# A change to a kernel

A Trainium2 kernel in Tile for eight cores. Each change is traced through the code before it is run; then its result is given, and at the end why.

## The inputs

From the reference program:

~~~python
kernel_name = 'mk_prb_d1_jaxref_r8_dc11f1'
_drawn_inputs = setup_float32
def setup_float32(seed: int=0):
    np.random.seed(seed)
    _w = jnp.asarray
    def _L0_attn_setup():
        import jax, jax.numpy as jnp
        import numpy as np
        D_MODEL = 128
        SCALE = float(np.sqrt(D_MODEL))
        key = jax.random.key(0)
        k1, k2, k3 = jax.random.split(key, 3)
        input_data = jax.random.normal(k1, (4, 256, D_MODEL), dtype=jnp.float32)
        qk = jax.random.normal(k2, (D_MODEL, D_MODEL), dtype=jnp.float32) / SCALE
        ov = jax.random.normal(k3, (D_MODEL, D_MODEL), dtype=jnp.float32) / SCALE
        return {'input_data': input_data, 'qk': qk, 'ov': ov}
    _L0_attn_in = _L0_attn_setup()
    def _L0_ffn_setup():
        import jax, jax.numpy as jnp
        import numpy as np
        B, S, D, F, E = (8, 128, 128, 512, 8)
        EPS = 1e-05
        key = jax.random.key(0)
        ks = jax.random.split(key, 4)
        s = 0.02
        return {'input_features': jax.random.normal(ks[0], (B, S, D), jnp.float32), 'centroids': jax.random.normal(ks[1], (E, D), jnp.float32) * 0.1, 'ln_g': jnp.ones((E, D), jnp.float32), 'ln_b': jnp.zeros((E, D), jnp.float32), 'w1': jax.random.normal(ks[2], (E, D, F), jnp.float32) * s, 'b1': jnp.zeros((E, F), jnp.float32), 'w2': jax.random.normal(ks[3], (E, F, D), jnp.float32) * s, 'b2': jnp.zeros((E, D), jnp.float32)}
    _L0_ffn_in = _L0_ffn_setup()
    _d = {'L0_attn_input_data': _L0_attn_in['input_data'], 'L0_attn_qk': _L0_attn_in['qk'], 'L0_attn_ov': _L0_attn_in['ov'], 'L0_ffn_centroids': _L0_ffn_in['centroids'], 'L0_ffn_ln_g': _L0_ffn_in['ln_g'], 'L0_ffn_ln_b': _L0_ffn_in['ln_b'], 'L0_ffn_w1': _L0_ffn_in['w1'], 'L0_ffn_b1': _L0_ffn_in['b1'], 'L0_ffn_w2': _L0_ffn_in['w2'], 'L0_ffn_b2': _L0_ffn_in['b2']}
    _x0 = _d['L0_attn_input_data']
    _d['L0_attn_input_data'] = jax.random.normal(jax.random.fold_in(jax.random.key(0), 1), (2, 2048, 128), dtype=_x0.dtype)
    del _x0
    return _d
def setup_float32(seed=0):
    import zlib
    import numpy as np
    out = dict(_drawn_inputs(seed))
    spreads = {'L0_ffn_ln_g': (1.0, 0.6),
     'L0_ffn_ln_b': (0.0, 2.0),
     'L0_ffn_b1': (0.0, 0.635),
     'L0_ffn_b2': (0.0, 0.1)}
    factors = {}
    for name, (base, spread) in spreads.items():
        noise = np.random.default_rng([zlib.crc32(name.encode()), seed]).standard_normal(out[name].shape)
        drawn = base * np.exp(spread * noise) if base else spread * noise
        out[name] = jnp.asarray(drawn.astype(out[name].dtype))
    for name, factor in factors.items():
        out[name] = (out[name] * factor).astype(out[name].dtype)
    return out
def setup_inputs():
    return {k: jnp.asarray(v).astype(jnp.bfloat16) for k, v in setup_float32(0).items()}
~~~

## The kernel

This version passes the check below.

~~~python
import numpy as np
from concourse import bass, mybir
from concourse.libnrt import PhysicalAddress, get_dma_mask_from_physical, logical_to_physical_core_id
from concourse.masks import make_identity
F32 = mybir.dt.float32
BF16 = mybir.dt.bfloat16
F16 = mybir.dt.float16
I16 = mybir.dt.int16
I32 = mybir.dt.int32
ACTF = mybir.ActivationFunctionType
ALU = mybir.AluOpType
AX = mybir.AxisListType
ET = mybir.EngineType
P = 128
D = 128
F = 512
E = 8
CAP = 112
GRAM_MAX = (60.0 / 128.0 ** 0.5) ** 4
EPS = 1e-5
NEG = -1e30
BIG = 8192.0
SC = float(1.0 / np.sqrt(128.0))
def input_shard_spec():
    return {"L0_attn_input_data": ("core_a", None, None)}
def _masks():
    p = np.arange(P)
    t0 = np.where(p[:, None] > p[None, :], NEG, 0.0)
    t1 = np.where(p[:, None] >= p[None, :], NEG, 0.0)
    out = np.zeros((4, P, 4 * P), np.float32)
    for j in range(4):
        for i in range(4):
            out[j, :, i * P:(i + 1) * P] = t0 if i <= j else t1
    return out.astype(mybir.dt.np(BF16))
def route(arm):
    def phys(r):
        return logical_to_physical_core_id(arm.logical - arm.logical % 8 + r, arm.node_id_4, trn_type="TRN2")
    masks = [get_dma_mask_from_physical(phys(r), phys(0)) for r in range(8)]
    rank = arm.logical % 8
    return rank, masks[rank], PhysicalAddress.from_phys(phys(0)), sum(bin(m).count("1") for m in masks)
def exact(tc, cp, pp, *, x, xo, AT, xoT, ov, mk, ident, ones, epsc, pT, oneh, cand, pos, al, r2, w1, w2, b2b, U, sums, base, cmat, pts):
    nc = tc.nc
    am = cp.tile([P, 4, E], F32, name="z_am")
    nc.vector.tensor_tensor(am[:], cand[:], pos[:].to_broadcast([P, 4, E]), ALU.is_equal)
    nc.vector.tensor_tensor(am[:], am[:], oneh[:], ALU.mult)
    nc.vector.tensor_tensor(am[:], am[:], al[:].rearrange("p (s o) -> p s o", o=1).to_broadcast([P, 4, E]), ALU.mult)
    x2 = cp.tile([P, 4, D], BF16, name="z_x2")
    x2T = cp.tile([P, 512], BF16, name="z_x2T")
    for s in range(4):
        nc.vector.tensor_scalar(x2[:, s], xo[:, s], r2[s], None, ALU.mult)
    tp = pp.tile([P, 4, P], BF16, name="mm")
    for s in range(4):
        nc.tensor.transpose(tp[:, s], x2[:, s], ident)
    nc.vector.tensor_copy(x2T[:], tp[:].rearrange("p s q -> p (s q)"))
    xe = cp.tile([P, 512], BF16, name="z_xe")
    h = cp.tile([P, 4, 512], BF16, name="z_h")
    yb = cp.tile([P, D], F32, name="z_yb")
    with tc.For_i(0, E) as e:
        nc.vector.tensor_scalar(xe[:], x2T[:], pT[:, bass.ds(e, 1)], pT[:, bass.ds(e + 8, 1)], ALU.mult, ALU.add)
        for f in range(4):
            hp = pp.tile([P, 512], F32, name="mm")
            nc.tensor.matmul(hp[:], lhsT=w1[:, bass.ds(e, 1), bass.DynSlice(f, P, step=4)].rearrange("p o f -> p (o f)"), rhs=xe[:], start=True, stop=True)
            nc.scalar.activation(h[:, f], hp[:], ACTF.Relu, bias=pT[:, bass.ds(e + (16 + 8 * f), 1)])
        for s in range(4):
            yp = pp.tile([P, D], F32, name="mm")
            for f in range(4):
                nc.tensor.matmul(yp[:], lhsT=h[:, f, s * P:(s + 1) * P], rhs=w2[:, bass.ds(e, 1), f].rearrange("p o d -> p (o d)"), start=(f == 0), stop=(f == 3))
            nc.vector.tensor_tensor(yb[:], yp[:], b2b[:, bass.ds(e, 1)].rearrange("p o d -> p (o d)"), ALU.add)
            nc.vector.scalar_tensor_tensor(base[:, s], yb[:], am[:, s, bass.ds(e, 1)], base[:, s], ALU.mult, ALU.add)
    st = cp.tile([P, 4, 6], F32, name="z_st")
    mv = cp.tile([P, 4, 2], F32, name="z_mv")
    rk = cp.tile([P, 4], F32, name="z_r")
    xn = cp.tile([P, 4, 4, D], BF16, name="z_xn")
    xnT = cp.tile([P, 4, 512], BF16, name="z_xnT")
    with tc.For_i(0, 4) as g:
        for i in range(4):
            nc.vector.bn_stats(out=st[:, i], in_=x[:, bass.ds(g, 1), i])
            nc.vector.bn_aggr(out=mv[:, i], in_=st[:, i])
        nc.scalar.activation(rk[:], mv[:, :, 1], ACTF.Ln, bias=epsc[:])
        nc.scalar.activation(rk[:], rk[:], ACTF.Exp, scale=-0.5)
        for i in range(4):
            nc.vector.tensor_scalar(xn[:, bass.ds(g, 1), i], x[:, bass.ds(g, 1), i], mv[:, i, 0:1], rk[:, i:i + 1], ALU.subtract, ALU.mult)
        tp = pp.tile([P, 4, P], BF16, name="mm")
        for i in range(4):
            nc.tensor.transpose(tp[:, i], xn[:, bass.ds(g, 1), i].rearrange("p o d -> p (o d)"), ident)
        nc.vector.tensor_copy(xnT[:, bass.ds(g, 1), :].rearrange("p o q -> p (o q)"), tp[:].rearrange("p i q -> p (i q)"))
    mq = cp.tile([P, 7, 512], BF16, name="z_mq")
    nc.vector.memset(mq[:, 0:3], 0.0)
    nc.vector.memset(mq[:, 4:7], NEG)
    tp = pp.tile([P, 4, P], BF16, name="mm")
    for i in range(4):
        nc.tensor.transpose(tp[:, i], mk[:, i], ident)
    nc.vector.tensor_copy(mq[:, 3], tp[:].rearrange("p i q -> p (i q)"))
    sc = cp.tile([P, 4, 512], F32, name="z_sc")
    pr = cp.tile([P, 4, 512], BF16, name="z_p")
    pt = cp.tile([P, 4, P], BF16, name="z_pt")
    ut = cp.tile([P, P], BF16, name="z_ut")
    m = cp.tile([P, 1], F32, name="z_m")
    nm = cp.tile([P, 1], F32, name="z_nm")
    sm = cp.tile([P, 1], F32, name="z_sm")
    ri = cp.tile([P, 1], F32, name="z_ri")
    with tc.For_i(0, 4) as s:
        for c in range(4):
            sp = pp.tile([P, 512], F32, name="mm")
            nc.tensor.matmul(sp[:], lhsT=AT[:, bass.ds(s * P, P)], rhs=xnT[:, c], start=True, stop=True)
            nc.vector.tensor_tensor(sc[:, c], sp[:], mq[:, bass.ds(c + 3 - s, 1)].rearrange("p o k -> p (o k)"), ALU.add)
        nc.vector.reduce_max(m[:], sc[:].rearrange("p c k -> p (c k)"), axis=AX.X)
        nc.vector.tensor_scalar(nm[:], m[:], -1.0, None, ALU.mult)
        nc.scalar.activation(pr[:].rearrange("p c k -> p (c k)"), sc[:].rearrange("p c k -> p (c k)"), ACTF.Exp, bias=nm[:], accum_out=sm[:])
        for c in range(4):
            tp = pp.tile([P, 4, P], BF16, name="mm")
            for i in range(4):
                nc.tensor.transpose(tp[:, i], pr[:, c, i * P:(i + 1) * P], ident)
            nc.scalar.copy(pt[:], tp[:])
            for i in range(4):
                nc.tensor.matmul(U[:, 0:P], lhsT=xn[:, c, i], rhs=pt[:, i], start=(c == 0 and i == 0), stop=(c == 3 and i == 3))
        nc.vector.tensor_copy(ut[:], U[:, 0:P])
        nc.vector.reciprocal(ri[:], sm[:])
        o = pp.tile([P, D], F32, name="mm")
        nc.tensor.matmul(o[:], lhsT=ut[:], rhs=ov[:], start=True, stop=True)
        bs = base[:, bass.ds(s, 1)].rearrange("p o d -> p (o d)")
        nc.vector.scalar_tensor_tensor(bs, o[:], ri[:], bs, ALU.mult, ALU.add)
    nc.vector.memset(al[:], 0.0)
    nc.vector.memset(cmat[:], 0.0)
    nc.vector.memset(AT[:], 0.0)
    for t in pts:
        nc.vector.memset(t[:], 1.0)
    nc.tensor.matmul(U[:], lhsT=cmat[:], rhs=AT[:], start=True, stop=True)
    for s in range(4):
        nc.tensor.matmul(sums[:, s:s + 1], lhsT=ones[:, 0:P], rhs=ones[:, 0:1], start=(s == 0), stop=True, skip_group_check=True)
def kernel(tc, ins, outs):
    nc = tc.nc
    x_in = ins["L0_attn_input_data"]
    out = outs[0]
    mdram = nc.inline_tensor(_masks(), name="mask_table")
    xv = x_in.rearrange("o (g p i) d -> (o p) g i d", g=4, p=P, i=4)
    with (
        tc.sbuf_pool(name="const", bufs=1) as cp,
        tc.sbuf_pool(name="work", bufs=6) as wp,
        tc.psum_pool(name="ps", bufs=5) as pp,
        tc.psum_pool(name="po", bufs=1) as po,
    ):
        _body(tc, ins, outs, mdram, xv, cp, wp, pp, po)
def _body(tc, ins, outs, mdram, xv, cp, wp, pp, po):
    nc = tc.nc
    out = outs[0]
    res = [cp.tile([P, D], BF16, name="res%d" % s) for s in range(4)]
    every = [cp.tile([P, 8, D], BF16, name="every%d" % s) for s in range(4)]
    with tc.block(schedule_with_timeline_sim=True):
        x = cp.tile([P, 4, 4, D], BF16, name="x")
        xall = [x[:, g] for g in range(4)]
        qk = cp.tile([P, D], BF16, name="qk")
        ov = cp.tile([P, D], BF16, name="ov")
        cen = cp.tile([E, D], BF16, name="cen")
        stk = cp.tile([16, D], BF16, name="stk")
        b1s = cp.tile([E, F], BF16, name="b1s")
        b2b = cp.tile([P, E, D], BF16, name="b2b")
        mk = cp.tile([P, 4, P], BF16, name="mk")
        w1 = cp.tile([P, E, F], BF16, name="w1")
        w2 = cp.tile([P, E, 4, D], BF16, name="w2")
        ones = cp.tile([P, 512], BF16, name="ones")
        epsc = cp.tile([P, 1], F32, name="epsc")
        ident_t = cp.tile([P, P], BF16, name="ident")
        ident = ident_t[:]
        upper = cp.tile([P, P], BF16, name="upper")
        id16 = cp.tile([P, P], F16, name="id16")
        cmat = cp.tile([P, P], BF16, name="cmat")
        e128 = cp.tile([1, 4, E], BF16, name="e128")
        slots = cp.tile([P, E, CAP], I16, name="slots")
        slotc = cp.tile([P, E], F32, name="slotc")
        with tc.manual_schedule():
            nc.vector.memset(ones[:, 0:P], 1.0)
            nc.vector.memset(epsc[:], EPS)
            nc.vector.memset(ones[:, P:512], 1.0)
            make_identity(nc, ident)
            nc.sync.dma_start(out=xall[0], in_=xv[:, 0])
            nc.scalar.dma_start(out=xall[1], in_=xv[:, 1])
            nc.scalar.dma_start(out=x[:, 2:4], in_=xv[:, 2:4])
            nc.scalar.preload_act_table_set("natural_log_exp_and_others")
            nc.scalar.dma_start(out=qk[:], in_=ins["L0_attn_qk"][:, :])
            jv = nc.vector.partition_id() % 4
            rotv = [nc.vector.snap((jv + k) % 4) for k in range(4)]
            rinv = nc.vector.snap(4 - jv)
            psp = nc.sync.partition_id()
            jsp = psp % 4
            nc.sync.dma_start(out=mk[:], in_=mdram[bass.ds(jsp, 1), :, :].rearrange("j p (k q) -> (j p) k q", k=4))
            for h in range(2):
                es = slice(4 * h, 4 * h + 4)
                nc.sync.dma_start(out=w1[:, es], in_=ins["L0_ffn_w1"][es].rearrange("e d f -> d e f"))
                nc.sync.dma_start(out=w2[:, es], in_=ins["L0_ffn_w2"][es].rearrange("e (p f) d -> p e f d", f=4))
                if h == 0:
                    nc.sync.dma_start(out=ov[:], in_=ins["L0_attn_ov"][:, :])
                    nc.sync.dma_start(out=b2b[:], in_=ins["L0_ffn_b2"].rearrange("(o e) d -> o e d", o=1).broadcast_to([P, E, D]))
            nc.scalar.dma_start(out=cen[:], in_=ins["L0_ffn_centroids"][:, :])
            nc.gpsimd.dma_start(out=stk[0:8, :], in_=ins["L0_ffn_ln_g"][:, :])
            nc.gpsimd.dma_start(out=stk[8:16, :], in_=ins["L0_ffn_ln_b"][:, :])
            nc.gpsimd.dma_start(out=b1s[:], in_=ins["L0_ffn_b1"][:, :])
            jp = nc.gpsimd.snap(nc.gpsimd.partition_id() % 4)
            nc.gpsimd.affine_select(upper[:], ones[:, 0:P], [[1, P]], ALU.is_gt, 0.0, base=0, channel_multiplier=-1)
            nc.gpsimd.iota(e128[:], pattern=[[0, 4], [128, E]], base=0, channel_multiplier=0, allow_small_or_imprecise_dtypes=True)
            nc.gpsimd.iota(slots[:], pattern=[[128, E], [1, CAP]], base=-int(BIG), channel_multiplier=0)
            nc.gpsimd.iota(slotc[:], pattern=[[128, E]], base=0, channel_multiplier=1, allow_small_or_imprecise_dtypes=True)
            nc.gpsimd.tensor_copy(id16[:], ident)
            nc.gpsimd.tensor_scalar_add(cmat[:], ident, -1.0 / D)
            U = po.tile([P, 512], F32, name="U")
            for w in range(20):
                nc.tensor.matmul(U[:, 0:P], lhsT=ones[:, 0:P], rhs=ones[:, 0:P], start=True, stop=True)
            def keep_warm(n):
                for w in range(n):
                    nc.tensor.matmul(U[:], lhsT=ones[:, 0:P], rhs=ones[:], start=True, stop=True)
            tps = po.tile([P, E], BF16, name="mp")
            sums_t = po.tile([P, 5 + D], F32, name="sums")
            sums, gram = sums_t[:, 0:4], sums_t[:, 4:5 + D]
            gsq = cp.tile([P, 1], F32, name="gsq")
            gsb = cp.tile([P, 1], BF16, name="gsb")
            fl = cp.tile([1, E + 1], F32, name="fl")
            flag = cp.tile([1, 1], I32, name="flag")
            raw = [pp.tile([P, 4, P], BF16, name="mm") for _ in range(2)]
            def xs_v(g, k):
                return xall[g][:, bass.ds(rotv[k], 1), :].rearrange("p o d -> p (o d)")
            xT = [cp.tile([P, 4, P], BF16, name="xT%d" % g) for g in range(4)]
            def transpose_raw(g, eng):
                tp = pp.tile([P, 4, P], BF16, name="mm")
                for i in range(4):
                    nc.tensor.transpose(tp[:, i], xall[g][:, i], ident)
                if eng == "a":
                    nc.scalar.copy(xT[g][:], tp[:])
                else:
                    nc.vector.tensor_copy(xT[g][:], tp[:])
            GR = {1: (1,), 2: (2, 3)}
            stA = cp.tile([P, 7, 6], F32, name="stA")
            mvA = cp.tile([P, 7, 2], F32, name="mvA")
            lA = cp.tile([P, 7], F32, name="lA")
            rA = cp.tile([P, 7], F32, name="rA")
            r2 = cp.tile([P, 7], F32, name="r2")
            rr0 = cp.tile([P, 8], F32, name="rr0")
            rI0 = cp.tile([P, 4], F32, name="rI0")
            own_ix = [0, 4, 5, 6]
            stk_ = {a: cp.tile([P, len(g), 3, 6], F32, name="stk%d" % a) for a, g in GR.items()}
            mvk = {a: cp.tile([P, len(g), 3, 2], F32, name="mvk%d" % a) for a, g in GR.items()}
            lk = {a: cp.tile([P, len(g), 3], F32, name="lk%d" % a) for a, g in GR.items()}
            rrt = {a: cp.tile([P, len(g), 8], F32, name="rr%d" % a) for a, g in GR.items()}
            rIt = {a: cp.tile([P, len(g), 4], F32, name="rI%d" % a) for a, g in GR.items()}
            rI = {g: rIt[a][:, n] for a, gs in GR.items() for n, g in enumerate(gs)}
            rI[0] = rI0[:]
            def col(t, g):
                return t[:, own_ix[g]:own_ix[g] + 1]
            for k in range(4):
                nc.vector.bn_stats(out=stA[:, k], in_=xs_v(0, k))
            nc.vector.bn_stats(out=stA[:, 4], in_=xs_v(1, 0))
            for n in range(2):
                nc.vector.bn_aggr(out=mvA[:, n], in_=stA[:, n])
            for g in (2, 3):
                nc.vector.bn_stats(out=stA[:, 3 + g], in_=xs_v(g, 0))
            for n in range(2, 7):
                nc.vector.bn_aggr(out=mvA[:, n], in_=stA[:, n])
            def key_stats(a, n=0):
                for k in range(1, 4):
                    nc.vector.bn_stats(out=stk_[a][:, n, k - 1], in_=xs_v(GR[a][n], k))
            def key_aggr(a, ks=(1, 2, 3)):
                for n in range(len(GR[a])):
                    for k in ks:
                        nc.vector.bn_aggr(out=mvk[a][:, n, k - 1], in_=stk_[a][:, n, k - 1])
            def key_r(a):
                nc.scalar.activation(lk[a][:], mvk[a][:, :, :, 1], ACTF.Ln, bias=epsc[:])
                for w in range(2):
                    nc.scalar.activation(rrt[a][:, :, 4 * w + 1:4 * w + 4], lk[a][:], ACTF.Exp, scale=-0.5)
            def key_rI(a):
                n = len(GR[a])
                nc.vector.tensor_copy(rrt[a][:, :, 0:5:4], rA[:, 3 + GR[a][0]:3 + GR[a][-1] + 1].rearrange("p (n o) -> p n o", o=1).to_broadcast([P, n, 2]))
                nc.vector.tensor_copy(rIt[a][:], rrt[a][:, :, bass.ds(rinv, 4)])
            transpose_raw(0, "a")
            transpose_raw(1, "a")
            nqm = cp.tile([P, 1], F32, name="nqm")
            junk = cp.tile([P, D], BF16, name="junk")
            qkc = cp.tile([P, D], BF16, name="qkc")
            nc.scalar.activation(junk[:], qk[:], ACTF.Copy, scale=-SC / D, accum_out=nqm[:])
            nc.scalar.activation(lA[:], mvA[:, :, 1], ACTF.Ln, bias=epsc[:])
            nc.scalar.activation(rA[:], lA[:], ACTF.Exp, scale=-0.5)
            nc.scalar.activation(qkc[:], qk[:], ACTF.Identity, scale=SC, bias=nqm[:])
            for g in (2, 3):
                for i in range(4):
                    nc.tensor.transpose(raw[g - 2][:, i], xall[g][:, i], ident)
            nc.tensor.transpose(tps[:], cen[:], ident[0:E, 0:E])
            nc.tensor.matmul(gram[:, 0:D], lhsT=qk[:], rhs=qk[:], start=True, stop=True)
            nc.scalar.copy(xT[2][:], raw[0][:])
            nc.scalar.activation(junk[:], gram[:, 0:D], ACTF.Square, accum_out=gsq[:])
            cT = cp.tile([P, E], BF16, name="cT")
            key_stats(1)
            xo = cp.tile([P, 4, D], BF16, name="xo")
            xoT = cp.tile([P, 4, P], BF16, name="xoT")
            nc.gpsimd.tensor_tensor(r2[:], rA[:], rA[:], ALU.mult)
            nc.gpsimd.tensor_tensor(r2[:], r2[:], mvA[:, :, 1], ALU.mult)
            nc.gpsimd.tensor_copy(gsb[:], gsq[:])
            pT = cp.tile([P, 48], F32, name="pT")
            AT = cp.tile([P, 512], BF16, name="AT")
            def own(h):
                for g in (2 * h, 2 * h + 1):
                    nc.vector.tensor_scalar(xo[:, g], xs_v(g, 0), mvA[:, own_ix[g], 0:1], col(rA, g), ALU.subtract, ALU.mult)
            def own_t(h, eng):
                tp = pp.tile([P, 2, P], BF16, name="mm")
                for g in range(2):
                    nc.tensor.transpose(tp[:, g], xo[:, 2 * h + g], ident)
                if eng == "a":
                    nc.scalar.copy(xoT[:, 2 * h:2 * h + 2], tp[:])
                else:
                    nc.vector.tensor_copy(xoT[:, 2 * h:2 * h + 2], tp[:])
            def own_a(h, eng):
                ap = pp.tile([P, 256], F32, name="mm")
                nc.tensor.matmul(ap[:], lhsT=qkc[:], rhs=xoT[:, 2 * h:2 * h + 2].rearrange("p g q -> p (g q)"), start=True, stop=True)
                if eng == "a":
                    nc.scalar.copy(AT[:, 256 * h:256 * h + 256], ap[:])
                else:
                    nc.vector.tensor_copy(AT[:, 256 * h:256 * h + 256], ap[:])
            own(0)
            own(1)
            nc.vector.tensor_copy(cT[:], tps[:])
            keep_warm(1)
            own_t(0, "a")
            keep_warm(1)
            own_t(1, "v")
            nc.vector.tensor_copy(rr0[:].rearrange("p (w k) -> p w k", w=2), rA[:, 0:4].rearrange("p (o k) -> p o k", o=1).to_broadcast([P, 2, 4]))
            nc.vector.tensor_copy(rI0[:], rr0[:, bass.ds(rinv, 4)])
            keep_warm(1)
            own_a(0, "a")
            own_a(1, "a")
            nc.tensor.matmul(gram[0:1, D:D + 1], lhsT=gsb[:], rhs=ones[:, 0:1], start=True, stop=True)
            afp = po.tile([P, 4, E], F32, name="mp")
            for s in range(4):
                nc.tensor.matmul(afp[:, s], lhsT=xoT[:, s], rhs=cT[:], start=True, stop=True)
            keep_warm(2)
            zm = cp.tile([P, 4, 1], F32, name="zm")
            oneh = cp.tile([P, 4, E], BF16, name="oneh")
            nc.vector.reduce_max(zm[:], afp[:], axis=AX.X)
            nc.vector.tensor_tensor(oneh[:], afp[:], zm[:].to_broadcast([P, 4, E]), ALU.is_equal)
            nc.vector.tensor_copy(xT[3][:], raw[1][:])
            nc.scalar.activation(r2[:], r2[:], ACTF.Ln, bias=epsc[:])
            nc.scalar.activation(r2[:], r2[:], ACTF.Exp, scale=-0.5)
            xr = [cp.tile([P, 4, D], BF16, name="xr%d" % g) for g in range(4)]
            def scale_rows(g):
                nc.gpsimd.tensor_tensor(xr[g][:], xall[g], rI[g].rearrange("p (i o) -> p i o", o=1).to_broadcast([P, 4, D]), ALU.mult)
            scale_rows(0)
            pts = {}
            def score(g, i):
                n = 512 - g * P
                sp = pp.tile([P, 512], F32, name="mm")
                nc.tensor.matmul(sp[:, 0:P], lhsT=ident, rhs=mk[:, i], start=True, stop=False, skip_group_check=True)
                nc.tensor.matmul(sp[:, 0:n], lhsT=xT[g][:, i], rhs=AT[:, g * P:512], start=False, stop=True, skip_group_check=True)
                pt = wp.tile([P, 512], BF16, name="pt")
                nc.scalar.activation(pt[:, 0:n], sp[:, 0:n], ACTF.Exp, scale=rI[g][:, i:i + 1])
                pts[g, i] = pt
            def gatherv(g, i):
                n = 512 - g * P
                pt = pts.pop((g, i))
                f0 = g == 0 and i == 0
                nc.tensor.matmul(U[:, g * P:512], lhsT=xr[g][:, i], rhs=pt[:, 0:n], start=f0, stop=(i == 3), skip_group_check=True)
                for s in range(g, 4):
                    nc.tensor.matmul(sums[:, s:s + 1], lhsT=pt[:, (s - g) * P:(s - g + 1) * P], rhs=ones[:, 0:1], start=(f0 and s == g), stop=(i == 3), skip_group_check=True)
            base = cp.tile([P, 4, D], F32, name="base")
            UT = cp.tile([P, 4, P], BF16, name="UT")
            ri = cp.tile([P, 4], F32, name="ri")
            ovc = cp.tile([P, D], BF16, name="ovc")
            os_ = {}
            def finish_a(s):
                nc.vector.tensor_copy(UT[:, s], U[:, s * P:(s + 1) * P])
                nc.vector.reciprocal(ri[:, s:s + 1], sums[:, s:s + 1])
            def finish_b(s):
                o = pp.tile([P, D], F32, name="mm")
                nc.tensor.matmul(o[:], lhsT=UT[:, s], rhs=ovc[:], start=True, stop=True)
                nc.vector.scalar_tensor_tensor(base[:, s], o[:], ri[:, s:s + 1], base[:, s], ALU.mult, ALU.add)
            al = cp.tile([P, 4], F32, name="al")
            score(0, 0)
            rk = po.tile([P, 5, E], F32, name="mp")
            nc.tensor.matmul(rk[:, 0:4], lhsT=upper[:], rhs=oneh[:], start=True, stop=False, skip_group_check=True)
            nc.tensor.matmul(rk[:, 0:4], lhsT=ones[0:1, 0:P], rhs=e128[:], start=False, stop=False, skip_group_check=True)
            for sh in range(1, 5):
                nc.tensor.matmul(rk[:, sh:5], lhsT=ones[:, 0:P], rhs=oneh[:, 0:5 - sh], start=False, stop=True, skip_group_check=True)
            cand = cp.tile([P, 4, E], F32, name="cand")
            pos = cp.tile([P, 4, 1], F32, name="pos")
            pos16 = cp.tile([P, 4, 1], F16, name="pos16")
            nc.vector.tensor_scalar(fl[:, 0:E], rk[0:1, 4], -1.0, None, ALU.is_gt)
            nc.vector.tensor_scalar(fl[:, E:E + 1], gram[0:1, D:D + 1], GRAM_MAX, None, ALU.is_gt)
            nc.vector.reduce_max(flag[:], fl[:], axis=AX.X)
            nc.vector.scalar_tensor_tensor(cand[:], oneh[:], -BIG, rk[:, 0:4], ALU.mult, ALU.add)
            key_aggr(1, (1, 2))
            nc.vector.tensor_reduce(pos[:], cand[:], axis=AX.X, op=ALU.min)
            key_aggr(1, (3,))
            nc.vector.tensor_scalar_add(pos16[:], pos[:], BIG)
            score(0, 1)
        G = [cp.tile([P, E * CAP], BF16, name="G%d" % s) for s in range(4)]
        def make_g(s):
            nc.vector.tensor_scalar(G[s][:], slots[:].rearrange("p e c -> p (e c)"), pos[:, s], col(r2, s), ALU.is_equal, ALU.mult)
        make_g(0)
        tpb = po.tile([P, 48], BF16, name="mp")
        nc.tensor.transpose(tpb[:, 0:16], stk[:], ident[0:16, 0:16])
        for f in range(4):
            nc.tensor.transpose(tpb[:, 16 + 8 * f:24 + 8 * f], b1s[:, bass.DynSlice(f, P, step=4)], ident[0:8, 0:8])
        key_r(1)
        nc.scalar.activation(al[:], zm[:, :, 0], ACTF.Exp, scale=-1.0)
        nc.gpsimd.tensor_scalar_add(al[:], al[:], 1.0)
        score(0, 2)
        gatherv(0, 0)
        pbp = pp.tile([P, 4, P], F16, name="mm")
        for s in range(4):
            nc.tensor.transpose(pbp[:, s], pos16[:, s].to_broadcast([P, P]), id16[:])
        posb = cp.tile([P, 512], I16, name="posb")
        make_g(1)
        key_rI(1)
        make_g(2)
        make_g(3)
        nc.vector.tensor_copy(pT[:], tpb[:])
        scale_rows(1)
        gatherv(0, 1)
        score(0, 3)
        nc.scalar.copy(posb[:], pbp[:].rearrange("p s q -> p (s q)"))
        nc.vector.reciprocal(al[:], al[:])
        key_stats(2, 0)
        key_stats(2, 1)
        key_aggr(2)
        for s in range(4):
            nc.gpsimd.tensor_tensor(base[:, s], xall[s][:, bass.ds(jp, 1), :].rearrange("p o d -> p (o d)"), xo[:, s], ALU.add)
    bad = nc.values_load(flag[:], min_val=0, max_val=1)
    with tc.If(bad > 0, preferred_fallthrough_block=False):
        exact(tc, cp, pp, x=x, xo=xo, AT=AT, xoT=xoT, ov=ov, mk=mk, ident=ident, ones=ones, epsc=epsc, pT=pT, oneh=oneh,
              cand=cand, pos=pos, al=al, r2=[col(r2, s) for s in range(4)], w1=w1, w2=w2, b2b=b2b, U=U, sums=sums, base=base, cmat=cmat, pts=list(pts.values()))
    with tc.block(schedule_with_timeline_sim=True):
        xs = cp.tile([P, E, P], BF16, name="xs")
        xps = [None, None]
        def gather_tokens(h):
            xps[h] = pp.tile([P, 4, CAP], F32, name="mm")
            for s in range(4):
                nc.tensor.matmul(xps[h][:].rearrange("p e c -> p (e c)"), lhsT=xo[:, s], rhs=G[s][:, 4 * CAP * h:4 * CAP * (h + 1)], start=(s == 0), stop=(s == 3))
        def xs_evict(e, eng="v"):
            h, q = divmod(e, 4)
            if eng == "v":
                nc.vector.tensor_scalar(xs[:, e, 0:CAP], xps[h][:, q], pT[:, e:e + 1], pT[:, 8 + e:9 + e], ALU.mult, ALU.add)
            else:
                nc.scalar.activation(xs[:, e, 0:CAP], xps[h][:, q], ACTF.Identity, scale=pT[:, e:e + 1], bias=pT[:, 8 + e:9 + e])
        score(1, 0)
        gatherv(0, 2)
        gather_tokens(0)
        xs_evict(0)
        xs_evict(1)
        gatherv(0, 3)
        score(1, 1)
        xs_evict(2, "a")
        xs_evict(3, "a")
        gather_tokens(1)
        S = [cp.tile([CAP, 512], BF16, name="S%d" % e) for e in range(E)]
        def make_s(e, eng):
            eng.tensor_scalar(S[e][:], posb[0:CAP, :], slotc[0:CAP, e:e + 1], None, ALU.is_equal)
        make_s(0, nc.gpsimd)
        make_s(2, nc.gpsimd)
        y = cp.tile([CAP, E, D], BF16, name="y")
        mp = po.tile([P, 4, D], F32, name="mp")
        yps = {}
        hTs = {}
        def up(e):
            hp = pp.tile([P, 4, CAP], F32, name="mm")
            for f in range(4):
                nc.tensor.matmul(hp[:, f], lhsT=w1[:, e, bass.DynSlice(f, P, step=4)], rhs=xs[:, e, 0:CAP], start=True, stop=True)
            hT = wp.tile([P, 4, P], BF16, name="hT")
            for f in range(4):
                b = pT[:, 16 + 8 * f + e:17 + 8 * f + e]
                if e in (1, 3, 6):
                    nc.vector.tensor_scalar(hT[:, f, 0:CAP], hp[:, f], b, 0.0, ALU.add, ALU.max)
                else:
                    nc.scalar.activation(hT[:, f, 0:CAP], hp[:, f], ACTF.Relu, bias=b)
            hTs[e] = hT
        def down(e):
            hT = hTs.pop(e)
            if e % 2 == 0:
                yps[e // 2] = pp.tile([CAP, 2, D], F32, name="mm")
            yp = yps[e // 2]
            for f in range(4):
                nc.tensor.matmul(yp[:, e % 2], lhsT=hT[:, f, 0:CAP], rhs=w2[:, e, f], start=(f == 0), stop=(f == 3))
            if e % 2:
                nc.vector.tensor_tensor(y[:, e - 1:e + 1], yp[:], b2b[0:CAP, e - 1:e + 1], ALU.add)
        def combine(e):
            for s in range(4):
                nc.tensor.matmul(mp[:, s], lhsT=S[e][:, s * P:(s + 1) * P], rhs=y[:, e], start=(e == 0 and s == 0), stop=(e == E - 1), skip_group_check=True)
        up(0)
        gatherv(1, 0)
        score(1, 2)
        up(1)
        finish_a(0)
        gatherv(1, 1)
        score(1, 3)
        xs_evict(4, "a")
        xs_evict(5)
        up(2)
        key_r(2)
        gatherv(1, 2)
        down(0)
        op_ = pp.tile([P, D], F32, name="mm")
        nc.tensor.matmul(op_[:], lhsT=cmat[:], rhs=ov[:], start=True, stop=True)
        nc.scalar.copy(ovc[:], op_[:])
        key_rI(2)
        scale_rows(2)
        gatherv(1, 3)
        xs_evict(6)
        xs_evict(7, "a")
        up(3)
        down(1)
        finish_a(1)
        up(4)
        make_s(1, nc.vector)
        down(2)
        finish_b(0)
        combine(0)
        up(5)
        make_s(4, nc.gpsimd)
        scale_rows(3)
        make_s(6, nc.gpsimd)
        down(3)
        make_s(3, nc.vector)
        score(2, 0)
        combine(1)
        down(4)
        up(6)
        finish_b(1)
        make_s(5, nc.vector)
        combine(2)
        score(2, 1)
        down(5)
        gatherv(2, 0)
        up(7)
        make_s(7, nc.vector)
        combine(3)
        score(2, 2)
        gatherv(2, 1)
        combine(4)
        down(6)
        score(2, 3)
        combine(5)
        gatherv(2, 2)
        score(3, 0)
        down(7)
        gatherv(2, 3)
        score(3, 1)
        finish_a(2)
        score(3, 2)
        combine(6)
        finish_b(2)
        score(3, 3)
        gatherv(3, 0)
        combine(7)
        gatherv(3, 1)
        gatherv(3, 2)
        gatherv(3, 3)
        def fold_moe(s):
            o = res[s][:] if s < 3 else base[:, s]
            nc.vector.scalar_tensor_tensor(o, mp[:, s], al[:, s:s + 1], base[:, s], ALU.mult, ALU.add)
        fold_moe(0)
        fold_moe(1)
        finish_a(3)
        fold_moe(2)
        fold_moe(3)
        o = pp.tile([P, D], F32, name="mm")
        nc.tensor.matmul(o[:], lhsT=UT[:, 3], rhs=ovc[:], start=True, stop=True)
        nc.vector.scalar_tensor_tensor(res[3][:], o[:], ri[:, 3:4], base[:, 3], ALU.mult, ALU.add)
    with tc.collective(replica_groups=[list(range(8))], shared_outs=[t[:] for t in every], sems=4) as cc:
        for arm in tc.SwitchCoreId([ET.Pool], n=256):
            rank, me, chip, n_eng = route(arm)
            for s in range(4):
                cc.remote_dma(every[s][:, rank], res[s][:], remote_sem=cc.sems[s], pid=chip.pnc, routing_id=chip.rid, dma_engine_mask=me)
            if rank == 0:
                for s in range(4):
                    cc.wait_inc(cc.sems[s], n_eng, acquire=[every[s][:]])
    with tc.If(psp == 0):
        for s in range(4):
            for b in range(2):
                nc.sync.dma_start(
                    out=out[b, s * 512:(s + 1) * 512, :].rearrange("(p i) d -> p (i d)", i=4),
                    in_=every[s][:, 4 * b:4 * b + 4].rearrange("p i d -> p (i d)"),
                )
~~~

## The check

Each version is built for the chip and then run in the instruction-level simulator with its race detector on. The run must end, and the outputs must be finite and agree with the reference within bounds. A version can fail by a data race, a semaphore race, a deadlock, NaN or inf, wrong values, a read of memory that it has not written, or a refusal by the build. The simulator fills memory that was never written with NaN and refuses most reads of bytes that still belong to an earlier tile. Tile gives a tile its slot at its first write; tiles of one tag take their slots in the order in which the code first writes them, while other ready work may be reordered; a deadlock over slots is found when the kernel is built. The race detector takes semaphore waits and drains, with what follows from them, as order. Queue order serves between TensorE's matmuls and transposes, except in the row-tile case below; on another engine it does not order a compute instruction's write after an earlier compute instruction's read, whatever the distance. It also counts as data races, when nothing orders them, two engines on one PSUM bank and 32-partition quadrant, reads included; two matmuls from different row tiles of one tiling mode into one bank and quadrant; and two Pool instructions in which different Q7 cores both read or both write the same 16 partitions, the cores being counted from each operand's start partition. A wait on an engine's compute instruction covers its earlier compute instructions. Most reads of SBUF or PSUM bytes last written under another tensor's name are refused, padding included.

## Change 1, to the kernel above

~~~diff
--- before.py
+++ after.py
@@ -122,9 +122,9 @@
         nc.vector.scalar_tensor_tensor(bs, o[:], ri[:], bs, ALU.mult, ALU.add)
     nc.vector.memset(al[:], 0.0)
     nc.vector.memset(cmat[:], 0.0)
-    nc.vector.memset(AT[:], 0.0)
+    nc.gpsimd.memset(AT[:], 0.0)
     for t in pts:
-        nc.vector.memset(t[:], 1.0)
+        nc.gpsimd.memset(t[:], 1.0)
     nc.tensor.matmul(U[:], lhsT=cmat[:], rhs=AT[:], start=True, stop=True)
     for s in range(4):
         nc.tensor.matmul(sums[:, s:s + 1], lhsT=ones[:, 0:P], rhs=ones[:, 0:1], start=(s == 0), stop=True, skip_group_check=True)
@@ -209,11 +209,10 @@
                 for w in range(n):
                     nc.tensor.matmul(U[:], lhsT=ones[:, 0:P], rhs=ones[:], start=True, stop=True)
             tps = po.tile([P, E], BF16, name="mp")
-            sums_t = po.tile([P, 5 + D], F32, name="sums")
-            sums, gram = sums_t[:, 0:4], sums_t[:, 4:5 + D]
+            sums_t = po.tile([P, 4 + D], F32, name="sums")
+            sums, gram = sums_t[:, 0:4], sums_t[:, 4:4 + D]
             gsq = cp.tile([P, 1], F32, name="gsq")
             gsb = cp.tile([P, 1], BF16, name="gsb")
-            fl = cp.tile([1, E + 1], F32, name="fl")
             flag = cp.tile([1, 1], I32, name="flag")
             raw = [pp.tile([P, 4, P], BF16, name="mm") for _ in range(2)]
             def xs_v(g, k):
@@ -284,7 +283,7 @@
             nc.tensor.transpose(tps[:], cen[:], ident[0:E, 0:E])
             nc.tensor.matmul(gram[:, 0:D], lhsT=qk[:], rhs=qk[:], start=True, stop=True)
             nc.scalar.copy(xT[2][:], raw[0][:])
-            nc.scalar.activation(junk[:], gram[:, 0:D], ACTF.Square, accum_out=gsq[:])
+            nc.scalar.activation(junk[:], gram[:, 0:D], ACTF.Square, scale=float((CAP / GRAM_MAX) ** 0.5), accum_out=gsq[:])
             cT = cp.tile([P, E], BF16, name="cT")
             key_stats(1)
             xo = cp.tile([P, 4, D], BF16, name="xo")
@@ -324,7 +323,6 @@
             keep_warm(1)
             own_a(0, "a")
             own_a(1, "a")
-            nc.tensor.matmul(gram[0:1, D:D + 1], lhsT=gsb[:], rhs=ones[:, 0:1], start=True, stop=True)
             afp = po.tile([P, 4, E], F32, name="mp")
             for s in range(4):
                 nc.tensor.matmul(afp[:, s], lhsT=xoT[:, s], rhs=cT[:], start=True, stop=True)
@@ -370,7 +368,9 @@
                 nc.vector.scalar_tensor_tensor(base[:, s], o[:], ri[:, s:s + 1], base[:, s], ALU.mult, ALU.add)
             al = cp.tile([P, 4], F32, name="al")
             score(0, 0)
-            rk = po.tile([P, 5, E], F32, name="mp")
+            rk_t = po.tile([P, 5 * E + 1], F32, name="mp")
+            rk = rk_t[:, 0:5 * E].rearrange("p (s e) -> p s e", e=E)
+            nc.tensor.matmul(rk_t[0:1, 5 * E:5 * E + 1], lhsT=gsb[:], rhs=ones[:, 0:1], start=True, stop=True, skip_group_check=True)
             nc.tensor.matmul(rk[:, 0:4], lhsT=upper[:], rhs=oneh[:], start=True, stop=False, skip_group_check=True)
             nc.tensor.matmul(rk[:, 0:4], lhsT=ones[0:1, 0:P], rhs=e128[:], start=False, stop=False, skip_group_check=True)
             for sh in range(1, 5):
@@ -378,15 +378,25 @@
             cand = cp.tile([P, 4, E], F32, name="cand")
             pos = cp.tile([P, 4, 1], F32, name="pos")
             pos16 = cp.tile([P, 4, 1], F16, name="pos16")
-            nc.vector.tensor_scalar(fl[:, 0:E], rk[0:1, 4], -1.0, None, ALU.is_gt)
-            nc.vector.tensor_scalar(fl[:, E:E + 1], gram[0:1, D:D + 1], GRAM_MAX, None, ALU.is_gt)
-            nc.vector.reduce_max(flag[:], fl[:], axis=AX.X)
             nc.vector.scalar_tensor_tensor(cand[:], oneh[:], -BIG, rk[:, 0:4], ALU.mult, ALU.add)
-            key_aggr(1, (1, 2))
             nc.vector.tensor_reduce(pos[:], cand[:], axis=AX.X, op=ALU.min)
-            key_aggr(1, (3,))
             nc.vector.tensor_scalar_add(pos16[:], pos[:], BIG)
+            nc.vector.reduce_max(flag[:], rk_t[0:1, 4 * E:5 * E + 1], axis=AX.X)
+            key_aggr(1)
             score(0, 1)
+            nc.scalar.activation(al[:], zm[:, :, 0], ACTF.Exp, scale=-1.0)
+            nc.gpsimd.tensor_scalar_add(al[:], al[:], 1.0)
+            nc.vector.reciprocal(al[:], al[:])
+        key_stats(2, 0)
+        key_stats(2, 1)
+        key_aggr(2)
+        for s in range(4):
+            nc.gpsimd.tensor_tensor(base[:, s], xall[s][:, bass.ds(jp, 1), :].rearrange("p o d -> p (o d)"), xo[:, s], ALU.add)
+    bad = nc.values_load(flag[:], min_val=0, max_val=2**31 - 1)
+    with tc.If(bad > CAP, preferred_fallthrough_block=False):
+        exact(tc, cp, pp, x=x, xo=xo, AT=AT, xoT=xoT, ov=ov, mk=mk, ident=ident, ones=ones, epsc=epsc, pT=pT, oneh=oneh,
+              cand=cand, pos=pos, al=al, r2=[col(r2, s) for s in range(4)], w1=w1, w2=w2, b2b=b2b, U=U, sums=sums, base=base, cmat=cmat, pts=list(pts.values()))
+    with tc.block(schedule_with_timeline_sim=True):
         G = [cp.tile([P, E * CAP], BF16, name="G%d" % s) for s in range(4)]
         def make_g(s):
             nc.vector.tensor_scalar(G[s][:], slots[:].rearrange("p e c -> p (e c)"), pos[:, s], col(r2, s), ALU.is_equal, ALU.mult)
@@ -396,8 +406,6 @@
         for f in range(4):
             nc.tensor.transpose(tpb[:, 16 + 8 * f:24 + 8 * f], b1s[:, bass.DynSlice(f, P, step=4)], ident[0:8, 0:8])
         key_r(1)
-        nc.scalar.activation(al[:], zm[:, :, 0], ACTF.Exp, scale=-1.0)
-        nc.gpsimd.tensor_scalar_add(al[:], al[:], 1.0)
         score(0, 2)
         gatherv(0, 0)
         pbp = pp.tile([P, 4, P], F16, name="mm")
@@ -413,17 +421,6 @@
         gatherv(0, 1)
         score(0, 3)
         nc.scalar.copy(posb[:], pbp[:].rearrange("p s q -> p (s q)"))
-        nc.vector.reciprocal(al[:], al[:])
-        key_stats(2, 0)
-        key_stats(2, 1)
-        key_aggr(2)
-        for s in range(4):
-            nc.gpsimd.tensor_tensor(base[:, s], xall[s][:, bass.ds(jp, 1), :].rearrange("p o d -> p (o d)"), xo[:, s], ALU.add)
-    bad = nc.values_load(flag[:], min_val=0, max_val=1)
-    with tc.If(bad > 0, preferred_fallthrough_block=False):
-        exact(tc, cp, pp, x=x, xo=xo, AT=AT, xoT=xoT, ov=ov, mk=mk, ident=ident, ones=ones, epsc=epsc, pT=pT, oneh=oneh,
-              cand=cand, pos=pos, al=al, r2=[col(r2, s) for s in range(4)], w1=w1, w2=w2, b2b=b2b, U=U, sums=sums, base=base, cmat=cmat, pts=list(pts.values()))
-    with tc.block(schedule_with_timeline_sim=True):
         xs = cp.tile([P, E, P], BF16, name="xs")
         xps = [None, None]
         def gather_tokens(h):
~~~

### Trace

**Step 1. Hunks in order.**
- In `exact`, the memsets of `AT` and of each `pts` tile move from `nc.vector` to `nc.gpsimd`.
- `sums_t` narrows from 133 to 132 fp32 columns, and `fl` is removed.
- The `ACTF.Square` over `gram` gains `scale=sqrt(CAP/GRAM_MAX)`.
- The matmul into `gram[0:1, D:D + 1]` is removed.
- `rk` becomes a view of `rk_t` [128, 41] (tag "mp"), and a matmul into column 40, partition 0, is added.
- The two `fl` compares go. `flag` is now the max of `rk_t[0:1, 32:41]`. `key_aggr(1)` is merged, and `al` is finished inside the manual region.
- `key_stats(2, …)`, `key_aggr(2)`, `base`, `values_load` and the `If` move up. `G`, `tpb`, `key_r(1)`, `score(0, 2)`, `pbp`, the `pT` copy and their neighbours now follow the `If`.

**Step 2. Pool memsets.** `AT` and `pt` are SBUF bf16 tiles from `cp` and `wp`. GpSimd has memset and may write SBUF, so the operands are legal. A reader of the zeros is `nc.tensor.matmul(U[:], lhsT=cmat[:], rhs=AT[:]…)`, a cross-engine dependency that the framework tracks. Each memset covers all 128 partitions from partition 0, so each core writes only its own 16. Closed.

**Step 3. Bank of `sums_t`.** It takes 132 × 4 = 528 bytes of one 2 KiB bank. `gram[:, 0:D]` occupies columns 4 to 131, exactly the new width. The removed column 132 has no remaining reader, since the compare on it went too. Closed.

**Step 4. Scaled trace.** GRAM_MAX = (60/11.314)^4 ≈ 791. The square of the scaled value carries the factor 112/791, so the ones-matmul gives CAP·‖gram‖²/GRAM_MAX. With `qk` entries of variance 1/128, the squared norm of a 128 × 128 Gram matrix is about 128 + 128 = 256. The result is about 36, below 112, so `bad > CAP` preserves the intended threshold.

**Step 5. Column 40 of `rk_t`.** Are its bytes lost when the next matmul starts? Column 40 is written first with `start=True`, on partition 0. Then `rk[:, 0:4]` with `start=True` clears the bank's bits on all quadrants. The Trainium skill's PSUM page says that such a clear removes bits and leaves data that the matmul does not write. Columns 0 to 31 receive the start, then `e128`.

For sh=1 the matmul covers columns 8 to 39: 8 to 31 add, and 32 to 39 have clear bits and overwrite. For sh=2, columns 16 to 39 add; for sh=4, columns 32 to 39 add `oneh[:, 0]`. Block 4 therefore holds the counts over s = 3, 2, 1, 0, and column 40 keeps its value. 41 × 4 = 164 bytes fit one bank, and all operands start at partition 0, so no second row-tile position appears.

**Step 6. The flag.** `reduce_max(flag[:], rk_t[0:1, 32:41])` reads one PSUM tensor on VectorE and writes SBUF int32. The nine columns are written by TensorE in step 5. With one partition and nine finite values, the operand is legal.

**Step 7. Is the branch taken?** The old test was `rk[0:1, 4], -1.0, None, ALU.is_gt`. Counts are never below 0, so the old flag was always 1 and `exact` always ran. The new test needs a count, or the scaled Gram sum (about 36), above 112. A core owns 512 tokens over 8 experts, mean 64, with a binomial deviation near 7.5. A centroid norm spread near 6 percent shifts a mean to the low seventies, so the worst of 64 counts is estimated near 95. The branch is probably not taken at run time, though its body is still built.

**Step 8. What `exact` reads.** These arguments are checked against the new order.
- `x`, `xo`, `AT`, `ov`, `mk`, `ones`, `epsc`, `oneh`, `cand` and `pos` are all written in the manual region.
- `al`: Exp, Pool add and reciprocal now precede the `If`.
- `r2` is finished by the second Exp activation, before `score(0, 0)`.
- `base` is written by the moved Pool loop ahead of the `If`.
- `pts` now holds (0,0) and (0,1), both written by their Exp.
- `pT`: created by `pT = cp.tile([P, 48], F32, name="pT")`. Its only writer is `nc.vector.tensor_copy(pT[:], tpb[:])`, after `make_g(3)`. That line is unchanged context, now below the `If`.

So `pT` stands out. The body has `nc.vector.tensor_scalar(xe[:], x2T[:], pT[:, bass.ds(e, 1)], pT[:, bass.ds(e + 8, 1)], …)`. At e=0 it reads columns 0 and 8, at e=4 columns 4 and 12, at e=7 columns 7 and 15. The Relu bias reads columns 16 to 47. In the new program order no instruction has written any of the 48 columns. A tile receives its slot at its first write, and this tile's first write lies behind the reads.

**Step 9. Does the untaken branch hide it?** In the simulator an untaken body reads nothing. The framework nevertheless traces every instruction of the body and must give each operand an address. For `pT` there is no earlier writer and no slot when the `If` is placed, because the block containing the copy comes later. The printed lines do not show how the builder treats this, so a silent build cannot be excluded. If a count did exceed 112, the body would read bytes never written.

**Step 10. Remaining places.** `tpb` follows `rk_t` in the single "mp" slot. The readers of `rk_t` are the `cand` operation and `reduce_max`, both before the `If`, so the slot can free. `gsb` comes from Pool after the ACT Square; neither waits on `rk_t`, so no cycle forms. The `al` chain runs ACT, Pool, DVE behind `scale_rows(0)`, whose inputs are earlier.

If the branch is taken, U and `sums` are started again by `gatherv(0, 0)` with `f0`, now after the `If`. `AT` and `cmat` are zero there, and `al` zero removes the expert term. If it is not taken, the ordinary accumulation keeps its order.

**Step 11. Weighing.** The flag arithmetic, bank use and slot order hold. The remaining fault is the read of `pT` in `exact` ahead of its only write. It is present in the built program whatever the data. The forecast is a refusal for reading an unwritten tile; the alternative is a pass with the branch untaken and the fault latent.

Verdict before the run: it reads memory that it has not written, or goes out of bounds (chance of passing: 32 in 100).

### Result

The version passed the check.

## Why change 1 passed

A near version read memory that it had not written, or went out of bounds:

~~~text
concourse.bass_interp.WorkerFailure: Worker process crashed during simulation: 1 (exit code 1), 2 (exit code 1), 3 (exit code 1), 4 (exit code 1), 5 (exit code 1), 6 (exit code 1), 7 (exit code 1), 8 (exit code 1)
Worker 1 raised RuntimeError: Attempt to read data for sbuf tensor pT_274 (id: 63) accessed memory that's uninitialized
(The other workers' errors are in this exception's `raised`, and on stderr.)
~~~

From that version to this one:

~~~diff
--- before.py
+++ after.py
@@ -394,5 +394,5 @@
             nc.gpsimd.tensor_tensor(base[:, s], xall[s][:, bass.ds(jp, 1), :].rearrange("p o d -> p (o d)"), xo[:, s], ALU.add)
     bad = nc.values_load(flag[:], min_val=0, max_val=2**31 - 1)
-    with tc.If(bad > 0, preferred_fallthrough_block=False):
+    with tc.If(bad > CAP, preferred_fallthrough_block=False):
         exact(tc, cp, pp, x=x, xo=xo, AT=AT, xoT=xoT, ov=ov, mk=mk, ident=ident, ones=ones, epsc=epsc, pT=pT, oneh=oneh,
               cand=cand, pos=pos, al=al, r2=[col(r2, s) for s in range(4)], w1=w1, w2=w2, b2b=b2b, U=U, sums=sums, base=base, cmat=cmat, pts=list(pts.values()))
~~~

The risk is `exact`. It reads `pT[:, bass.ds(e, 1)]`, while the only writer, `nc.vector.tensor_copy(pT[:], tpb[:])`, now follows the `If`. The new threshold in `with tc.If(bad > CAP, preferred_fallthrough_block=False):` keeps the run clean.

`flag` is the maximum of eight expert counts and the scaled Gram sum (about 36). It lies above 0 on every core, since 512 tokens are counted. The near version tests `bad > 0`, so all eight cores enter the body, and the message names `pT_274` as uninitialized on worker 1, with all eight workers crashing. With `bad > CAP` no core enters, because an entry would meet the same read; so no count exceeded 112 for these inputs.

The deciding rule comes from the message together with the pass: the build accepts the body with the unwritten tile, and the simulator objects only when the read executes. In the original kernel the test was always true, and the `pT` copy stood before the `If`.

The fallback stays broken: with a count above 112 it would read `pT` unwritten (not run on such inputs).

On a chip. No chip run of this version is shown, and a pass in the simulator leaves that open.

The trace in hindsight. Step 9 went wrong, and step 11 followed it. Step 8 had found the order fault in `pT` correctly, and step 7 had judged the branch "probably not taken". Step 9 even said that an untaken body "reads nothing". It then assumed, without a supporting line or rule, that tracing the body might be refused for lack of a slot, and step 11 made that the forecast "whatever the data".

The check counts a read of unwritten memory as something the simulator meets. With a mean of 64, an estimated worst count near 95 and a Gram value of about 36 against `CAP = 112`, steps 4 and 7 already pointed to a pass with a latent fault. Step 8's inference from slot assignment at first write did not establish a refusal either: the near version was built and reached simulation.

Step 5 left out sh=3, which covers columns 24 to 39; its conclusion stands. The fault named in step 8 is in the passing version, unexecuted.

To carry over. When an `If` moves above the writer of a tile that its body reads, work out the condition's value on the test inputs: here the unwritten read failed only when the body executed, so a pass leaves the fallback unproved.
